# A change to a kernel

A Trainium2 kernel in raw Bass. Each change is traced through the code before it is run; then its result is given, and at the end why.

## The inputs

From the reference program:

~~~python
kernel_name = 'mk_recurrent_d2_jaxref_r8_f7e1cc'
~~~

The reference program's inputs, by name, type and shape:

~~~text
L0_attn_x: float32 [4, 256, 256]
L0_attn_Wq: float32 [256, 256]
L0_attn_Wk: float32 [256, 256]
L0_attn_Wv: float32 [256, 256]
L0_attn_Wo: float32 [256, 256]
L0_ffn_router_weight: float32 [16, 256]
L0_ffn_router_bias: float32 [16]
L0_ffn_gate_up_proj: float32 [16, 256, 512]
L0_ffn_gate_up_proj_bias: float32 [16, 512]
L0_ffn_down_proj: float32 [16, 256, 256]
L0_ffn_down_proj_bias: float32 [16, 256]
L1_attn_Wqk: float32 [256, 256]
L1_attn_bqk: float32 [256]
L1_attn_Wv: float32 [256, 256]
L1_attn_bv: float32 [256]
L1_attn_Wu: float32 [256, 256]
L1_attn_bu: float32 [256]
L1_attn_Wo: float32 [256, 256]
L1_attn_bo: float32 [256]
L1_attn_ln_g: float32 [256]
L1_attn_ln_b: float32 [256]
L1_ffn_router_w: float32 [256, 32]
L1_ffn_w_gate: float32 [32, 256, 96]
L1_ffn_w_up: float32 [32, 256, 96]
L1_ffn_w_down: float32 [32, 96, 256]
L1_ffn_ws_gate: float32 [256, 512]
L1_ffn_ws_up: float32 [256, 512]
L1_ffn_ws_down: float32 [512, 256]
~~~

## The kernel

This version passes the check below. Parts that the changes do not touch are left out, as marked.

~~~python
import concourse.bass as bass
from concourse import mybir
from contextlib import ExitStack
P = 128
D = 256
KD = D // P
TOK = 1024
NTT = TOK // P
TOPK = 4
HEADS, DH = 16, 16
BATCH, SEQ = 4, 256
HALF = 8
MASKED = 1.0e30
E0, F0 = 16, 256
E1, F1 = 32, 96
SH = 512
LIMIT, ALPHA = 7.0, 1.702
EPS = 1e-5
def tiles_needed(experts):
    return TOK * TOPK // P + experts - 1
NT0, NT1 = tiles_needed(E0), tiles_needed(E1)
C_ID, C_IOTA, C_TOK, C_MASK, C_TRI, C_BD, C_COS, C_SIN, C_PMOD, C_END = (
# ... lines 23 to 44 left out
def build_program(nc, x, consts, wqkv0, wo0, wr0, rb0, gub0, dnb0, gu0, dn0,
                  wqvu1, b768, wo1, lnrow, bo1, wr1, gu1, dn1, wsgu, wsdn, out):
    f32, f32r, bf16, i32, u32 = mybir.dt.float32, mybir.dt.float32r, mybir.dt.bfloat16, mybir.dt.int32, mybir.dt.uint32
    ALU, ACT, AX = mybir.AluOpType, mybir.ActivationFunctionType, mybir.AxisListType
    ctx = ExitStack()
    with ctx:
        def sb(name, shape, dt=f32):
            return ctx.enter_context(nc.sbuf_tensor(name, shape, dt))
        def sem(name):
            return ctx.enter_context(nc.semaphore(name))
        xn_dram = [nc.dram_tensor(f"xn_rows{n}", (TOK, D), f32, kind="Internal").ap() for n in (0, 1)]
        ys_dram = [nc.dram_tensor(f"sorted_rows{n}", (nt * P, D), f32, kind="Internal").ap()
                   for n, nt in ((0, NT0), (1, NT1))]
        cst = sb("cst", [P, C_END])
        ident = cst[:, C_ID:C_ID + P]
# ... lines 60 to 64 left out
        tri_bf = sb("tri_bf", [P, P], bf16)
        ones_bf = sb("ones_bf", [P, P], bf16)
        ones_e = sb("ones_e", [P, E1])
        big = sb("experts", [P, E0 * KD * 2 * F0 + E0 * KD * D])
# ... lines 69 to 87 left out
        rb0_sb = sb("rb0", [P, E0])
        gub_bf = sb("gub_bf", [96, 2 * F0], bf16)
        dnb_bf = sb("dnb_bf", [96, D], bf16)
        xr = sb("xr", [P, NTT, D])
# ... lines 92 to 167 left out
        texi = sb("texi", [P, P], i32)
        selc = sb("selc", [96, NT0], bf16)
        bcol = sb("bcol", [P, 4, NT0])
        idx4 = sb("idx4", [P, 2, TOPK], u32)
        stk = sb("stk", [P, 2, 2, SEQ])
        mxs = sb("mxs", [P, 6, 2])
        rec = sb("rec", [P, 2, HALF])
        ps = ctx.enter_context(nc.psum_tensor("ps", [P, 8, 512], f32))
# ... lines 176 to 185 left out
        class Layer:
            def __init__(self, n):
                self.n, self.E, self.F, self.NT = n, (E0, E1)[n], (F0, F1)[n], (NT0, NT1)[n]
                self.KF, self.FP = -(-self.F // P), min(self.F, P)
                self.xnT = (xnT0, xnT1)[n]
# ... lines 191 to 212 left out
                if n == 0:
# ... lines 214 to 217 left out
                    self.u_ready = sem("up_ready")
                else:
                    self.hT_done = sem("hidden_turned")
                    self.hT_ready = sem("hT_ready")
# ... lines 222 to 224 left out
                self.y_done = sem(f"down_done{n}")
                self.y_ready = sem(f"weighted_ready{n}")
                self.y_stored = [sem(f"weighted_stored{n}_{j}") for j in range(4)]
                self.icol4 = sem(f"index_rows{n}")
# ... lines 229 to 234 left out
        L = [Layer(0), Layer(1)]
        (s_rope, s_vst, s_stkT, s_stk, s_sc, s_mx, s_exp, s_pT, s_pTr, s_pTa, s_pv, s_otr, s_oa, s_rec, s_on,
         s_oT, s_oTr, s_wo, s_s, s_fp, s_f, s_fe, s_sil) = map(sem, (
            "rope_done", "v_columns_ready", "stack_turned",
# ... lines 239 to 252 left out
        def ge(eng, s, v):
            if v > 0:
                eng.wait_ge(s, v)
        def run_steps(total, body, stages):
            for u in range(min(lag for lag, _, _ in stages), total + max(lag for lag, _, _ in stages)):
                for lag, every, work in stages:
                    v = u - lag
                    if v % every == 0 and 0 <= v < total:
                        work(v // every, v // every % (body // every))
        def run_tiles(s, stages, rows=()):
            body = 8 if s.n else 4
            def slot4(work):
                return lambda t, j: work(t, t % 4)
            tile_stages = [(lag, every, slot4(work)) for lag, every, work in stages]
            run_steps(s.NT, body, tile_stages + (list(rows) if s.n else []))
        def run_pairs(stages):
            run_steps(BATCH * HEADS // 2, BATCH * HEADS // 2, stages)
        MIXED = (("up", 0), ("up", 1), ("keys", 0), ("up", 2), ("keys", 1), ("queries", 0), ("up", 3), ("keys", 2),
                 ("queries", 1), ("up", 4), ("keys", 3), ("queries", 2), ("up", 5), ("queries", 3))
        block = ctx.enter_context(nc.Block())
        @block.sync
        def _(sp):
# ... lines 275 to 284 left out
            def load_experts0(c):
                e = slice(c * 4, c * 4 + 4)
                sp.dma_start(dn0_sb.rearrange("p (e n) -> p e n", e=E0)[:, e, :], dn0[:, e, :]).then_inc(s_w0, 16)
            load_experts0(0)
            load_experts0(1)
            def store_xn(s):
                for i in range(NTT):
                    sp.wait_ge(s.xn_ready, i + 1)
                    sp.dma_start(xn_dram[s.n][i * P:(i + 1) * P, :], xn[:, i, :]).then_inc(s.xn_stored, 16)
            now = [sp.alloc_register(f"weights_of{j}") for j in range(4)]
            def tile_weights(upto):
                for t in range(upto - 4, upto):
                    tile_weight(t)
            def tile_weight(t):
                if t == 0:
                    sp.wait_ge(L[0].idx_ready, 1)
                if t % 4 == 0:
                    sp.load(now, texi[0:1, t:t + 4])
                e = sp.snap(now[t % 4], min_val=0, max_val=E0 - 1)
                if t >= 4:
                    sp.wait_ge(L[0].gu_done, t - 3)
                sp.dma_start(gw[:, t % 4, :], gu0[:, bass.ds(e, 1), :].rearrange("p o n -> p (o n)")).then_inc(L[0].w_full[t % 4], 16)
            def store_tiles(s):
                rows = ys_dram[s.n].rearrange("(t p) d -> t p d", p=P)
                def store(t, j):
                    sp.wait_ge(s.y_ready, t + 1)
                    sp.dma_start(rows[t], ybuf[:, j, :]).then_inc(s.y_stored[j], 16)
                for t in range(s.NT + 2):
                    if s.n == 0 and t + 4 < s.NT:
                        tile_weight(t + 4)
                    if t >= 2:
                        store(t - 2, (t - 2) % 4)
# ... lines 317 to 327 left out
            store_tiles(L[0])
            sp.wait_ge(L[0].y_done, NT0)
            for c in range(8):
                sp.wait_ge(s_f, c + 3)
# ... lines 332 to 346 left out
        def _(po):
            chain = [0]
            def link(ins):
                chain[0] += 1
                ins.then_inc(s_pool, 1)
                po.wait_ge(s_pool, chain[0])
            def onehots(s):
                for i in range(NTT):
                    po.wait_ge(s.eq_ready, i + 1)
                    eq = eq4[:, i % 4, :, 0:s.NT]
                    po.tensor_tensor(bmat[:, i % 4, :, s.NT:2 * s.NT], eq, wtop[:, i, :].unsqueeze(2).broadcast_to([P, TOPK, s.NT]), ALU.mult)
                    po.tensor_tensor(bmat[:, i % 4, :, 0:s.NT], eq, tokid[:, i:i + 1].unsqueeze(2).broadcast_to([P, TOPK, s.NT]), ALU.mult)\
                      .then_inc(s.ab_ready, 1)
# ... lines 360 to 362 left out
                def gather(t):
                    if t >= 4:
                        po.wait_ge(s.xgT_done, t - 3)
                    po.indirect_dma_start(xg[:, t % 4, :], None, xn_dram[s.n],
                                          bass.IndirectOffsetOnAxis(ap=gidx[:, t:t + 1], axis=0))\
                      .then_inc(s.xg_full[t % 4], 16)
# ... lines 369 to 378 left out
            def rotate(i, tt, n):
# ... lines 380 to 382 left out
                def wide(a, lo, hi):
                    return a[:, :, lo:hi].unsqueeze(2).broadcast_to([P, 2, HEADS, hi - lo])
                po.tensor_tensor(rtmp[:, :, :, 0:half], raw[:, :, :, half:DH], wide(st, 0, half), ALU.mult).then_inc(s_rst, 1)
                po.tensor_tensor(rtmp[:, :, :, half:DH], raw[:, :, :, 0:half], wide(st, half, DH), ALU.mult).then_inc(s_rst, 1)
# ... lines 387 to 391 left out
            def gather_back(s, i, j):
                po.tensor_copy(idx4[:, j, :], slotu[s.n][:, bass.ds(i * TOPK, TOPK)]).then_inc(s.icol4, 1)
                po.wait_ge(s.icol4, i + 1)
                for k in range(TOPK):
                    po.indirect_dma_start(cg[:, j, k, :], None, ys_dram[s.n],
                                          bass.IndirectOffsetOnAxis(ap=idx4[:, j, k:k + 1], axis=0))\
                      .then_inc(s.cg_full[j], 16)
            def tiles_stored(s):
                for j in range(4):
                    po.wait_ge(s.y_stored[j], 16 * ((s.NT - j + 3) // 4))
            link(po.memset(gub_bf[:, :], 0.0))
            link(po.memset(dnb_bf[:, :], 0.0))
            po.wait_ge(s_bias, 96)
            po.wait_ge(s_dve, 1)
            for full, part, n in ((gub_f, gub_bf, 2 * F0), (dnb_f, dnb_bf, D)):
                for j in range(3):
                    rows = slice(32 * j, 32 * j + E0)
# ... lines 409 to 415 left out
            def fetch(b, j):
                if b >= 1:
                    po.wait_ge(s_f, b * 2 + j + 1)
                po.tensor_copy(idx4[:, j, :], slotu[0][:, bass.ds(b * 2 * TOPK + j * TOPK, TOPK)]).then_inc(L[0].icol4, 1)
                po.wait_ge(L[0].icol4, b * 2 + j + 1)
                for k in range(TOPK):
                    po.indirect_dma_start(cg[:, j, k, :], None, ys_dram[0],
                                          bass.IndirectOffsetOnAxis(ap=idx4[:, j, k:k + 1], axis=0)).then_inc(L[0].cg_full[j], 16)
            tiles_stored(L[0])
            for b in range(BATCH):
                fetch(b, 0)
                fetch(b, 1)
# ... lines 428 to 442 left out
        def _(ac):
            ac.wait_ge(s_dve, 1)
            ac.activation(rstd[:, 0:1], ones_e[:, 0:1], ACT.Sqrt)
            def norm_and_turn(s):
                ac.wait_ge(s.ve_ready, 1)
                ac.activation(sd[:, :], sd[:, :], ACT.Sqrt).then_inc(s.sd_ready, 1)
                for i in range(NTT):
                    ac.wait_ge(s.xT_done, i + 1)
                    ac.activation(s.xnT[:, :, i * P:(i + 1) * P],
                                  ps[:, i % 2, 0:D].rearrange("p (k t) -> p k t", k=KD), ACT.Copy)\
                      .then_inc(s.xnT_ready, 1)
            def top_exp(s):
                ac.wait_ge(s.wexp_in, 1)
                ac.activation(wraw[:, :, :], wraw[:, :, :], ACT.Exp).then_inc(s.wexp_out, 1)
            def tiles(s):
                ac.wait_ge(s.idx_ready, 1)
                def turn(t, j):
                    ac.wait_ge(s.xgT_done, t + 1)
                    if t >= 2:
                        ac.wait_ge(s.gu_done, t - 1)
                    ac.activation(xgT[:, j % 2, :, :], ps[:, j % 2, 0:D].rearrange("p (k t) -> p k t", k=KD), ACT.Copy)\
                      .then_inc(s.xgT_ready, 1)
                def gate(t, j):
                    if s.n == 0:
                        ac.wait_ge(s.g_ready, t + 1)
                        ac.activation(sig[:, j % 2, 0:s.F], gbuf[:, j % 2, :], ACT.Sigmoid, scale=ALPHA)\
                          .then_inc(s.sig_ready, 1)
                    else:
                        ac.wait_ge(s.gu_done, t + 1)
                        if t >= 2:
                            ac.wait_ge(s.h_ready, t - 1)
                        ac.activation(sig[:, j % 2, 0:s.F], ps[:, 2 + j % 2, 0:s.F], ACT.Sigmoid)\
                          .then_inc(s.sig_ready, 1)
                def weigh(t, j):
                    ac.wait_ge(s.y_done, t + 1)
                    if t >= 4:
                        ac.wait_ge(s.y_stored[j], (t - j) * 4)
                    ac.activation(ybuf[:, j, :], ps[:, 6 + j % 2, 0:D], ACT.Copy, scale=wtile[:, t:t + 1])\
                      .then_inc(s.y_ready, 1)
                def row_sigmoid(i, j):
                    ac.wait_ge(s_z, i * 3 + 3)
                    if i >= 1:
                        ac.wait_ge(s_rowm, i)
                    ac.activation(rowsig, rows1[:, 1:3, bass.ds(i, 1), :].rearrange("p w o n -> p (w o) n"), ACT.Sigmoid)\
                      .then_inc(s_e, 1)
# ... lines 488 to 491 left out
            def qkv0(i):
                ac.wait_ge(L[0].qkv_done, i + 1)
                b0 = 4 + 2 * (i % 2)
                ac.activation(qk_raw[:, i, :], ps[:, b0, :], ACT.Copy).then_inc(L[0].qkv_read, 1)
                ac.activation(v_rows[:, i, :], ps[:, b0 + 1, 0:D], ACT.Copy).then_inc(L[0].qkv_read, 1)
# ... lines 497 to 501 left out
            def stack(n, j):
                ac.wait_ge(s_stkT, n + 1)
                ac.activation(stk[:, n % 2, :, :], ps[:, 7, :].rearrange("p (w t) -> p w t", w=2), ACT.Copy).then_inc(s_stk, 1)
            def probs(half):
                def work(p, j):
                    h = 2 * p + half
                    ac.wait_ge(s_mx, h * 2 + 2)
                    for tt, cols in ((0, slice(0, P)), (1, slice(P, 3 * P))):
                        ins = ac.activation(pr[h % len(pr)][:, cols], pr[h % len(pr)][:, cols], ACT.Exp,
                                            bias=mxs[:, h % len(pr), tt:tt + 1], scale=-1.0)
                    ins.then_inc(s_exp, 1)
                return work
            def values(half):
                def work(b, j):
                    if b > 0:
                        ac.wait_ge(s_pv, 4 * b + 2 * half - 2)
                    ac.activation(vst[:, half, :, :, 0:DH], v_rows[:, bass.ds(b * 2, 2), HALF * DH * half:HALF * DH * (half + 1)]
                                  .rearrange("p t (h d) -> p t h d", d=DH), ACT.Copy).then_inc(s_vst, 1)
                return work
            def probs_turned_act(p, j):
                ac.wait_ge(s_pT, 2 * p + 2)
                if p >= 4:
                    ac.wait_ge(s_pv, p // 2 - 1)
                ac.activation(prT[2 * p % 8 + 1], ps[:, 5, 0:3 * P], ACT.Copy).then_inc(s_pTa, 1)
            def attended(n, j):
                ac.wait_ge(s_pv, n + 1)
                if n >= 2:
                    ac.wait_ge(s_oa, n // 2)
                ac.activation(otb[:, n % 2 * SEQ:(n % 2 + 1) * SEQ], ps[:, 6, n % 2 * SEQ:(n % 2 + 1) * SEQ], ACT.Copy).then_inc(s_otr, 1)
            def turned0(n, j):
                ac.wait_ge(s_oT, n + 1)
                ac.activation(oTs[:, n % 2, :], ps[:, 7, 0:SEQ], ACT.Copy).then_inc(s_oTr, 1)
            def gate_tanh(b, j):
                ac.wait_ge(s_f, b * 2 + 4)
                ac.activation(ftanh, fsum, ACT.Tanh, scale=0.5).then_inc(s_fe, 1)
            run_pairs([(0, 8, values(0)), (4, 8, values(1)), (-1, 2, stack), (0, 1, probs(0)), (8, 4, turned0), (2, 1, probs_turned_act), (0, 1, probs(1)),
                       (4, 2, attended), (10, 8, gate_tanh)])
            norm_and_turn(L[1])
            def qvu1(i):
                ac.wait_ge(L[1].qkv_done, i + 1)
                b0 = 4 + 2 * (i % 2)
                ac.activation(att[:, 0:6144].rearrange("p (w t n) -> p w t n", w=3, t=NTT)[:, :, i, :],
                              psf[:, b0 * 512:b0 * 512 + 3 * D].rearrange("p (w n) -> p w n", w=3), ACT.Copy)\
                  .then_inc(L[1].qkv_read, 1)
# ... lines 546 to 550 left out
            ac.wait_ge(s_z, 3 * NTT)
            for b in range(BATCH):
                ac.activation(qexp[:, 2 * b:2 * b + 2, :], q1r[:, 2 * b:2 * b + 2, :], ACT.Exp).then_inc(s_qe, 1)
            def shared(n):
                ac.wait_ge(s_shd, n + 1)
                if n >= 2:
                    ac.wait_ge(s_shr, n - 1)
                ac.activation(shs[:, n % 2, :], ps[:, n % 2, :], ACT.Sigmoid).then_inc(s_shsig, 1)
            for what, n in MIXED:
                if what == "up":
                    shared(n)
                elif what == "keys":
                    ac.wait_ge(s_qT1, n + 1)
                    ac.activation(q1T[:, :, n * SEQ:(n + 1) * SEQ], ps[:, 4 + n % 2, :].rearrange("p (g t) -> p g t", g=2), ACT.Copy)\
                      .then_inc(s_qT1r, 1)
                else:
                    ac.wait_ge(s_o1, n + 1)
                    ac.activation(a1r[:, 2 * n:2 * n + 2, :], ps[:, 6 + n % 2, :].rearrange("p (t n) -> p t n", t=2), ACT.Copy)\
# ... lines 569 to 589 left out
        def _(pe):
            now = [pe.alloc_register(f"expert_now{j}") for j in range(4)]
            before = [pe.alloc_register(f"expert_before{j}") for j in range(4)]
            def turn_and_route(s):
                pe.wait_ge(s_cst, 16)
                pe.wait_ge(s_wr if s.n == 0 else s_small1, 32 if s.n == 0 else 48)
                for i in range(NTT + 1):
                    if i < NTT:
                        pe.wait_ge(s.xn_ready, i + 1)
                        if i >= 2:
                            pe.wait_ge(s.xnT_ready, i - 1)
                        for k in range(KD):
                            mm = pe.transpose(ps[:, i % 2, k * P:(k + 1) * P], xn[:, i, k * P:(k + 1) * P], ident)
                        mm.then_inc(s.xT_done, 1)
                    if i >= 1:
                        pe.wait_ge(s.xnT_ready, i)
                        for k in range(KD):
                            mm = pe.matmul(ps[:, 2, (i - 1) * s.E:i * s.E], s.xnT[:, k, (i - 1) * P:i * P],
                                           s.wr[:, k, :], start=(k == 0), stop=(k == KD - 1))
                mm.then_inc(s.logits_done, 1)
            def project(s, i):
                if i == 0:
                    if s.n == 0:
                        pe.wait_ge(s_wqkv, 16)
                    else:
                        pe.wait_ge(s_wqvu1, 16)
                if i >= 2:
                    pe.wait_ge(s.qkv_read, (i - 1) * (2 if s.n == 0 else 1))
                b0 = 4 + 2 * (i % 2)
                for n0, n1 in ((0, 512), (512, 768)):
                    for k in range(KD):
                        mm = pe.matmul(psf[:, b0 * 512 + n0:b0 * 512 + n1], s.xnT[:, k, i * P:(i + 1) * P],
                                       wqkv_sb[:, k, n0:n1], start=(k == 0), stop=(k == KD - 1))
                mm.then_inc(s.qkv_done, 1)
            def rank(s):
                pe.wait_ge(s.m_ready, 1)
                pe.wait_ge(s_cbf, 2)
                cnt = mcnt[:, 0:NTT * s.E].rearrange("p (t e) -> p t e", e=s.E)
                out3 = ps[:, 3, 0:NTT * s.E].rearrange("p (t e) -> p t e", e=s.E)
                pe.matmul(out3, tri_bf[:, :], cnt, start=True, stop=False)
                for j in range(NTT - 1):
                    n = NTT - 1 - j
                    pe.matmul(out3[:, j + 1:NTT, :], ones_bf[:, :], cnt[:, j, :].unsqueeze(1).broadcast_to([P, n, s.E]),
                              start=False, stop=(j == NTT - 2))
                for j in range(NTT):
                    mm = pe.matmul(ps[:, 3, 256:256 + s.E], ones_bf[:, :], cnt[:, j, :], start=(j == 0), stop=(j == NTT - 1))
                mm.then_inc(s.rank_done, 1)
            def tile_experts(s):
                pe.wait_ge(s.m_ready, 2)
                pe.matmul(ps[:, 3, 384:384 + P], texcol[:, :].broadcast_to([P, P]), ident, start=True, stop=True).then_inc(s.rank_done, 1)
            def place(s, i):
                pe.wait_ge(s.ab_ready, i + 1)
                for k in range(TOPK):
                    mm = pe.matmul(ps[:, 2, 0:2 * s.NT], amat[:, i % 4, k, :], bmat[:, i % 4, k, 0:2 * s.NT],
                                   start=(i == 0 and k == 0), stop=(i == NTT - 1 and k == TOPK - 1))
                mm.then_inc(s.ab_used, 1)
            def tiles(s):
                pe.wait_ge(s.idx_ready, 1)
                if s.n == 0:
                    pe.wait_ge(s_w0, 64)
                    pe.wait_ge(s_bsp, 1)
                else:
                    pe.wait_ge(s_w1, 256)
                    pe.wait_ge(s_tab1, 80)
                gu, dn = gu1_sb, (dn0_sb, dn1_sb)[s.n]
                def experts(g, j):
                    if g > 0:
                        for a, b in zip(before, now):
                            pe.reg_mov(a, b)
                    pe.load(now, texi[0:1, g * 4:g * 4 + 4])
                def turn(t, j):
                    pe.wait_ge(s.xg_full[j], (t + (4 - j)) * 4)
                    if t >= 2:
                        pe.wait_ge(s.xgT_ready, t - 1)
                    for k in range(KD):
                        mm = pe.transpose(ps[:, j % 2, k * P:(k + 1) * P], xg[:, j, k * P:(k + 1) * P], ident)
                    mm.then_inc(s.xgT_done, 1)
                def up(t, j):
                    e = pe.snap(now[j], min_val=0, max_val=s.E - 1)
                    if t >= 2:
                        pe.wait_ge(s.u_ready if s.n == 0 else s.h_ready, t - 1)
                    b0, w = 2 + j % 2, 2 * s.F
                    pe.wait_ge(s.xgT_ready, t + 1)
                    if s.n == 0:
                        if t == 1:
                            pe.wait_ge(s.bcol_ready, 1)
                        pe.wait_ge(s.w_full[j], (t + (4 - j)) * 4)
                        for m in range(4):
                            for k in range(KD):
                                mm = pe.matmul(ps[:, b0, m * P:(m + 1) * P], gw[:, j, k * w + m * P:k * w + (m + 1) * P],
                                               xgT[:, j % 2, k, :], start=(k == 0), stop=(k == KD - 1))
                    else:
                        for k in range(KD):
                            mm = pe.matmul(ps[:, b0, 0:w], xgT[:, j % 2, k, :], gu[:, bass.ds(e * (KD * w) + k * w, w)],
                                           start=(k == 0), stop=(k == KD - 1))
                    mm.then_inc(s.gu_done, 1)
                def turn_h(t, j):
                    if t == 0:
                        pe.wait_ge(s.qkv_read, NTT)
                    pe.wait_ge(s.h_ready, t + 1)
                    if t >= 2:
                        pe.wait_ge(s.hT_ready, t - 1)
                    for k in range(s.KF):
                        mm = pe.transpose(ps[0:s.FP, 4 + j % 2, k * P:(k + 1) * P], hbuf[:, j % 2, k * s.FP:(k + 1) * s.FP], ident)
                    mm.then_inc(s.hT_done, 1)
                def down(t, j):
                    e = pe.snap((now if j == 0 else before)[j], min_val=0, max_val=s.E - 1)
                    if t == 0 and s.n == 0:
                        pe.wait_ge(s.qkv_read, 2 * NTT)
                    if t >= 2:
                        pe.wait_ge(s.y_ready, t - 1)
                    if s.n == 0:
                        pe.matmul(ps[:, 6 + j % 2, 0:D], selc[:, t:t + 1].broadcast_to([96, P]), dnb_bf[:, :],
                                  start=True, stop=False)
                    pe.wait_ge(s.h_ready if s.n == 0 else s.hT_ready, t + 1)
                    for k in range(s.KF):
                        mm = pe.matmul(ps[:, 6 + j % 2, 0:D], hT[0:s.FP, j % 2, k, :],
                                       dn[0:s.FP, bass.ds(e * (s.KF * D) + k * D, D)],
                                       start=(s.n == 1 and k == 0), stop=(k == s.KF - 1))
                    mm.then_inc(s.y_done, 1)
                if s.n == 0:
                    for m in range(4):
                        mm = pe.matmul(ps[:, 3, m * NT0:(m + 1) * NT0], gub_bf[:, m * P:(m + 1) * P], selc[:, :], start=True, stop=True)
                    mm.then_inc(s.bcol_done, 1)
                    run_tiles(s, [(0, 1, turn), (1, 1, up), (0, 4, experts), (3, 1, down)])
                else:
                    run_tiles(s, [(0, 1, turn), (1, 1, up), (0, 4, experts), (2, 1, turn_h), (3, 1, down)])
            turn_and_route(L[0])
            project(L[0], 0)
            project(L[0], 1)
            rank(L[0])
            for i in range(2, 4):
                project(L[0], i)
            tile_experts(L[0])
            for i in range(NTT):
                place(L[0], i)
            for i in range(4, NTT):
                project(L[0], i)
            tiles(L[0])
            pe.wait_ge(s_wo0, 16)
            pe.wait_ge(s_rope, NTT)
            def turn_stack(n, j):
                if n == 0:
                    pe.wait_ge(L[0].y_ready, NT0 - 1)
                if n >= 1:
                    pe.wait_ge(s_stk, n)
                if n >= 5 and n % 2 == 1:
                    pe.wait_ge(s_oTr, (n - 3) // 2)
                if n >= 8 and n % 4 == 0:
                    pe.wait_ge(s_s, n // 4 - 1)
                for w in range(2):
                    for tt in range(2):
                        at = (2 * (n // 4) + tt) * 512 + w * D + (n // 2 % 2) * P + (n % 2) * DH
                        mm = pe.transpose(ps[:, 7, (2 * w + tt) * P:(2 * w + tt + 1) * P], att[:, at:at + P], ident)
                mm.then_inc(s_stkT, 1)
            def scores(p, j):
                n = p // 2
                if p % 2 == 0:
                    pe.wait_ge(s_stk, n + 1)
                if p >= 2:
                    pe.wait_ge(s_mx, 4 * p - 4)
                for tt, cols in ((0, slice(0, P)), (1, slice(P, 3 * P))):
                    for r in (p % 2 * 2, p % 2 * 2 + 1):
                        rows = slice(32 * r, 32 * r + DH)
                        mm = pe.matmul(ps[:, r, cols], stk[rows, n % 2, 0, tt * P:(tt + 1) * P],
                                       stk[rows, n % 2, 1, 0:(tt + 1) * P], start=True, stop=True)
                        if tt == 1:
                            mm.then_inc(s_sc, 1)
            def turn_probs(p, j):
                for h in (2 * p, 2 * p + 1):
                    pe.wait_ge(s_exp, h + 1)
                    if p >= 1:
                        pe.wait_ge((s_pTr, s_pTa)[h % 2], p)
                    for n in range(3):
                        mm = pe.transpose(ps[:, 4 + h % 2, n * P:(n + 1) * P], pr[h % len(pr)][:, n * P:(n + 1) * P], ident)
                    mm.then_inc(s_pT, 1)
            def attend(n, j):
                if n == 0:
                    pe.wait_ge(L[0].y_ready, NT0)
                if n % 2 == 0:
                    pe.wait_ge(s_vst, n // 2 + 1)
                pe.wait_ge(s_pTr, 2 * n + 2)
                pe.wait_ge(s_pTa, 2 * n + 2)
                if n >= 1:
                    pe.wait_ge(s_otr, n)
                for tt in range(2):
                    for r in range(4):
                        o = ps[32 * r:32 * r + 32, 6, n % 2 * SEQ + tt * P:(n % 2 + 1) * SEQ]
                        src = prT[n % 2 * 4 + r]
                        mm = pe.matmul(o, vst[:, n // 2 % 2, tt, n % 2 + 2 * r, :], src[:, 0:SEQ] if tt == 0 else src[:, SEQ:3 * P],
                                       start=(tt == 0), stop=(tt == 1))
                mm.then_inc(s_pv, 1)
            def turn_back(m, j):
                pe.wait_ge(s_otr, 2 * m + 2)
                pe.wait_ge(s_stk, min(2 * m + 5, 4 * BATCH))
                if m >= 1:
                    pe.wait_ge(s_oTr, m)
                if m >= 2 and m % 2 == 0:
                    pe.wait_ge(s_s, m // 2)
                for tt in range(2):
                    for q in range(2):
                        rows = ps[:, 7, tt * SEQ:(tt + 1) * SEQ].rearrange("p (r q d) -> p q r d", q=2, d=32)[:, q, :, :]
                        mm = pe.transpose(rows, otb[:, q * SEQ + tt * P:q * SEQ + (tt + 1) * P], ident)
                mm.then_inc(s_oa, 1)
            def turn_rows(m, j):
                pe.wait_ge(s_on, m + 1)
                for tt in range(2):
                    mm = pe.transpose(ps[:, 7, tt * P:(tt + 1) * P], ost[:, tt, :], ident)
                mm.then_inc(s_oT, 1)
            def project0(tt):
                def work(b, j):
                    if tt == 0:
                        pe.wait_ge(s_oTr, b * 2 + 2)
                        pe.wait_ge(s_stk, min(4 * b + 8, 4 * BATCH))
                    for k in range(KD):
                        mm = pe.matmul(ps[:, 7, tt * D:(tt + 1) * D], oTs[:, k, tt * P:(tt + 1) * P], wo0_sb[:, k, :],
                                       start=(k == 0), stop=(k == KD - 1))
                    if tt == 1:
                        mm.then_inc(s_wo, 1)
                return work
            run_pairs([(0, 1, scores), (-1, 2, turn_stack), (2, 1, turn_probs), (4, 2, attend),
                       (7, 4, turn_back), (8, 4, turn_rows), (13, 8, project0(0)), (13, 8, project0(1))])
            pe.wait_ge(s_s, BATCH)
            turn_and_route(L[1])
            project(L[1], 0)
            project(L[1], 1)
            rank(L[1])
            for i in range(2, 5):
                project(L[1], i)
            tile_experts(L[1])
            for i in range(NTT):
                place(L[1], i)
            for i in range(5, NTT):
                project(L[1], i)
            tiles(L[1])
            def shared_up(n):
                h, m = n // 4, n % 4
                if n >= 2:
                    pe.wait_ge(s_shr, n - 1)
                for w in range(2):
                    for k in range(KD):
                        mm = pe.matmul(ps[:, n % 2 + 2 * w, :], wsgu_sb[:, k, w * SH + m * P:w * SH + (m + 1) * P],
                                       L[1].xnT[:, k, h * 512:(h + 1) * 512], start=(k == 0), stop=(k == KD - 1))
                mm.then_inc(s_shd, 1)
            def shared_down(i):
                if i == 0 or i == 4:
                    pe.wait_ge(s_shr, i + 4)
                if i >= 2:
                    pe.wait_ge(L[1].f_ready, i - 1)
                for m in range(4):
                    mm = pe.matmul(ps[:, 4 + i % 2, 0:D], shg[:, i // 4, m, (i % 4) * P:(i % 4 + 1) * P], wsdn_sb[:, m, :],
                                   start=(m == 0), stop=(m == 3))
                mm.then_inc(s_sdn, 1)
            def keys_values(b):
                if b == 0:
                    pe.wait_ge(L[1].y_ready, NT1)
                pe.wait_ge(s_row1, b + 1)
                if b >= 2:
                    pe.wait_ge(s_qT1r, b - 1)
                    pe.wait_ge(s_a1, b - 1)
                    pe.wait_ge(s_bn1, b - 1)
                for g in range(2):
                    for tt in range(2):
                        mm = pe.transpose(ps[:, 4 + b % 2, g * SEQ + tt * P:g * SEQ + (tt + 1) * P],
                                          q1r[:, 2 * b + tt, g * P:(g + 1) * P], ident)
                mm.then_inc(s_qT1, 1)
                for g in range(2):
                    for tt in range(2):
                        i = 2 * b + tt
                        mm = pe.matmul(ps[:, 6 + b % 2, g * P:(g + 1) * P], q1r[:, i, g * P:(g + 1) * P], v1r[:, i, g * P:(g + 1) * P],
                                       start=(tt == 0), stop=(tt == 1))
                mm.then_inc(s_kv, 1)
            def queries(b):
                pe.wait_ge(s_kvr, b + 1)
                pe.wait_ge(s_qT1r, b + 1)
                for tt in range(2):
                    for g in range(2):
                        mm = pe.matmul(ps[:, 6 + b % 2, tt * D + g * P:tt * D + (g + 1) * P],
                                       q1T[:, g, b * SEQ + tt * P:b * SEQ + (tt + 1) * P], kvb[:, b % 2, g, :], start=True, stop=True)
                mm.then_inc(s_o1, 1)
            for what, n in MIXED:
                if what == "up":
                    shared_up(n)
                elif what == "keys":
                    keys_values(n)
                else:
                    queries(n)
            shared_up(6)
            shared_up(7)
            for i in range(NTT + 1):
                if i < NTT:
                    shared_down(i)
                    pe.wait_ge(s_a1n, i + 1)
                    if i >= 2:
                        pe.wait_ge(s_a1Tr, i - 1)
                    for k in range(KD):
                        mm = pe.transpose(ps[:, 6 + i % 2, k * P:(k + 1) * P], a1r[:, i, k * P:(k + 1) * P], ident)
                    mm.then_inc(s_a1T, 1)
                if i >= 1:
                    pe.wait_ge(s_a1Tr, i)
                    if i == 1:
                        pe.wait_ge(s_shr, 8)
                    if i >= 3:
                        pe.wait_ge(s_s1, i - 2)
                    for k in range(KD):
                        mm = pe.matmul(ps[:, (i - 1) % 2, 0:D], a1T[:, (i - 1) % 2, k, :], wo1_sb[:, k, :],
                                       start=(k == 0), stop=(k == KD - 1))
                    mm.then_inc(s_wo1, 1)
        @block.vector
        def _(ve):
            chain = [0]
            def link(ins):
                chain[0] += 1
                ins.then_inc(s_dve, 1)
                ve.wait_ge(s_dve, chain[0])
            def normalise(s):
                if s.n == 0:
                    for i in range(NTT):
                        if i % 4 == 0:
                            ve.wait_ge(s_x[i // 4], 16)
                        ins = ve.bn_stats(bnst[:, i, :], xr[:, i, :])
                    link(ins)
                for i in range(NTT):
                    ins = ve.bn_aggr(mv[:, i, :], bnst[:, i, :])
                link(ins)
                ve.tensor_scalar(sd[:, :], mv[:, :, 1], EPS, None, ALU.add).then_inc(s.ve_ready, 1)
                if s.n == 0:
                    ve.wait_ge(s_cst, 16)
                    for dst, c in ((tri_bf, C_TRI),):
                        ve.tensor_copy(dst[:, :], cst[:, c:c + P]).then_inc(s_cbf, 1)
                ve.wait_ge(s.sd_ready, 1)
                link(ve.reciprocal(rstd[:, :], sd[:, :]))
                for i in range(NTT):
                    ve.tensor_scalar(xn[:, i, :], xr[:, i, :], mv[:, i, 0:1], rstd[:, i:i + 1], ALU.subtract, ALU.mult)\
                      .then_inc(s.xn_ready, 1)
            def route(s):
                E, NT = s.E, s.NT
                lg = lgt[:, 0:NTT * E].rearrange("p (t e) -> p t e", e=E)
                ohv = oh[:, 0:NTT * TOPK * E].rearrange("p (t k e) -> p t k e", t=NTT, e=E) if NTT * TOPK * E <= 1024 else None
                s4 = sl4[:, 0:NTT * TOPK * E].rearrange("p (t k e) -> p t k e", t=NTT, e=E)
                if s.n == 0:
                    ve.wait_ge(s_wr, 32)
                ve.wait_ge(s.logits_done, 1)
                out_l = ps[:, 2, 0:NTT * E].rearrange("p (t e) -> p t e", e=E)
                if s.n == 0:
                    link(ve.tensor_tensor(lg, out_l, rb0_sb[:, :].unsqueeze(1).broadcast_to([P, NTT, E]), ALU.add))
                else:
                    link(ve.tensor_copy(lg, out_l))
                for i in range(NTT):
                    ins = ve.max(top[:, i, :], lg[:, i, :])
                link(ins)
                ve.tensor_tensor(wraw[:, :, :], top[:, :, 0:TOPK], top[:, :, 0:1].broadcast_to([P, NTT, TOPK]), ALU.subtract)\
                  .then_inc(s.wexp_in, 1)
                for i in range(NTT):
                    ins = ve.max_index(topi[:, i, :], top[:, i, :], lg[:, i, :])
                link(ins)
                link(ve.tensor_copy(topf[:, :, :], topi[:, :, 0:TOPK]))
                oh2 = oh[:, 0:NTT * TOPK * E].rearrange("p (n e) -> p n e", e=E)
                link(ve.tensor_tensor(oh2, iota[:, 0:E].unsqueeze(1).broadcast_to([P, NTT * TOPK, E]),
                                      topf[:, :, :].rearrange("p t k -> p (t k)").unsqueeze(2).broadcast_to([P, NTT * TOPK, E]),
                                      ALU.is_equal))
                with nc.allow_low_precision("zeros and ones: a token's four experts differ"):
                    ve.tensor_reduce(mcnt[:, 0:NTT * E].rearrange("p (t e) -> p t e", e=E), ohv.rearrange("p t k e -> p t e k"),
                                     AX.X, ALU.add).then_inc(s.m_ready, 1)
                ve.wait_ge(s.wexp_out, 1)
                link(ve.tensor_reduce(wsum[:, :], wraw[:, :, :], AX.X, ALU.add))
                link(ve.reciprocal(wsum[:, :], wsum[:, :]))
                link(ve.tensor_tensor(wtop[:, :, :], wraw[:, :, :], wsum[:, :].unsqueeze(2).broadcast_to([P, NTT, TOPK]), ALU.mult))
                ve.wait_ge(s.rank_done, 1)
                link(ve.tensor_scalar(nti[:, 0:E], ps[:, 3, 256:256 + E], float(P - 1), None, ALU.add))
                link(ve.tensor_scalar(nti[:, 0:E], nti[:, 0:E], 7, 7, ALU.arith_shift_right, ALU.logical_shift_left))
                link(ve.tensor_copy(nts[:, 0:E], nti[:, 0:E]))
                link(ve.tensor_tensor_scan(enda[:, 0:E], ones_e[:, 0:E], nts[:, 0:E], 0.0, ALU.mult, ALU.add))
                link(ve.tensor_tensor(base[:, 0:E], enda[:, 0:E], nts[:, 0:E], ALU.subtract))
                link(ve.tensor_tensor(lg, ps[:, 3, 0:NTT * E].rearrange("p (t e) -> p t e", e=E),
                                      base[:, 0:E].unsqueeze(1).broadcast_to([P, NTT, E]), ALU.add))
                link(ve.tensor_tensor(s4, ohv, lg.unsqueeze(2).broadcast_to([P, NTT, TOPK, E]), ALU.mult))
                link(ve.tensor_reduce(slotf[:, :], s4.rearrange("p t k e -> p (t k) e"), AX.X, ALU.add))
                ve.tensor_copy(slotu[s.n][:, :], slotf[:, :])
                link(ve.tensor_copy(sloti[:, :], slotf[:, :]))
                ve.tensor_scalar(tq[:, :], sloti[:, :], 7, None, ALU.arith_shift_right)
                link(ve.tensor_scalar(sloti[:, :], sloti[:, :], P - 1, None, ALU.bitwise_and))
                ve.tensor_copy(tqf[:, :], tq[:, :])
                link(ve.tensor_copy(smf[:, :], sloti[:, :]))
                link(ve.tensor_scalar(nts[:, 0:E], enda[:, 0:E], 1.0 / P, tokid[:, 0:1], ALU.mult, ALU.is_le))
                link(ve.tensor_reduce(texcol[:, :], nts[:, 0:E], AX.X, ALU.add))
                ve.tensor_scalar(texcol[:, :], texcol[:, :], float(E - 1), None, ALU.min).then_inc(s.m_ready, 1)
                for i in range(NTT):
                    if i >= 4:
                        ve.wait_ge(s.ab_used, i - 3)
                    pick = slice(i * TOPK, (i + 1) * TOPK)
                    ve.tensor_tensor(amat[:, i % 4, :, :], iota.unsqueeze(1).broadcast_to([P, TOPK, P]),
                                     smf[:, pick].unsqueeze(2).broadcast_to([P, TOPK, P]), ALU.is_equal)
                    ve.tensor_tensor(eq4[:, i % 4, :, 0:NT], iota[:, 0:NT].unsqueeze(1).broadcast_to([P, TOPK, NT]),
                                     tqf[:, pick].unsqueeze(2).broadcast_to([P, TOPK, NT]), ALU.is_equal).then_inc(s.eq_ready, 1)
                ve.wait_ge(s.rank_done, 2)
                ve.tensor_copy(texi[:, :], ps[:, 3, 384:384 + P])
                if s.n == 0:
                    link(ve.tensor_scalar(selc[:, :], ps[0:96, 3, 384:384 + NT], pmod[0:96, :], None, ALU.is_equal))
                ve.wait_ge(s.ab_used, NTT)
                link(ve.tensor_copy(gidx[:, 0:NT], ps[:, 2, 0:NT]))
                ve.tensor_copy(wtile[:, 0:NT], ps[:, 2, NT:2 * NT]).then_inc(s.idx_ready, 1)
            def tiles(s):
                F = s.F
                def gate(t, j):
                    ve.wait_ge(s.gu_done, t + 1)
                    if s.n == 0:
                        gu = ps[:, 2 + j % 2, :].rearrange("p (m t) -> p m t", m=4)
                        g2, u2 = (a[:, j % 2, :].rearrange("p (m t) -> p m t", m=2) for a in (gbuf, ubuf))
                        ve.tensor_scalar(g2[:, 0, :], gu[:, 0, :], bcol[:, 0, t:t + 1], LIMIT, ALU.add, ALU.min)
                        ve.tensor_scalar(g2[:, 1, :], gu[:, 1, :], bcol[:, 1, t:t + 1], LIMIT, ALU.add, ALU.min).then_inc(s.g_ready, 1)
                        ve.tensor_scalar(u2[:, 0, :], gu[:, 2, :], bcol[:, 2, t:t + 1], LIMIT + 1.0, ALU.add, ALU.min)
                        ve.tensor_scalar(u2[:, 1, :], gu[:, 3, :], bcol[:, 3, t:t + 1], LIMIT + 1.0, ALU.add, ALU.min).then_inc(s.u_ready, 1)
                        ve.wait_ge(s.u_ready, t + 1)
                        ve.scalar_tensor_tensor(out=ubuf[:, j % 2, :], in0=ubuf[:, j % 2, :], scalar=1.0 - LIMIT, in1=gbuf[:, j % 2, :],
                                                op0=ALU.max, op1=ALU.mult).then_inc(s.h1_ready, 1)
                        ve.wait_ge(s.h1_ready, t + 1)
                        ve.wait_ge(s.sig_ready, t + 1)
                        if t >= 2:
                            ve.wait_ge(s.y_done, t - 1)
                        ve.tensor_tensor(hT[:, j % 2, :, :], ubuf[:, j % 2, :].rearrange("p (m t) -> p m t", m=2),
                                         sig[:, j % 2, :].rearrange("p (m t) -> p m t", m=2), ALU.mult).then_inc(s.h_ready, 1)
                    else:
                        g, u = ps[:, 2 + j % 2, 0:F], ps[:, 2 + j % 2, F:2 * F]
                        ve.wait_ge(s.sig_ready, t + 1)
# ... lines 1015 to 1019 left out
                def turned(t, j):
                    ve.wait_ge(s.hT_done, t + 1)
                    if t >= 2:
                        ve.wait_ge(s.y_done, t - 1)
                    ve.tensor_copy(hT[0:s.FP, j % 2, 0:s.KF, :],
                                   ps[0:s.FP, 4 + j % 2, 0:s.KF * P].rearrange("p (k t) -> p k t", t=P)).then_inc(s.hT_ready, 1)
                def row_bias(w):
                    def work(i, j):
                        row = rows1[:, w, bass.ds(i, 1), :].rearrange("p o n -> p (o n)")
                        ve.tensor_tensor(row, row, b768_sb[:, w * D:(w + 1) * D], ALU.add).then_inc(s_z, 1)
                    return work
                def row_silu(i, j):
                    ve.wait_ge(s_e, i + 1)
                    vu = rows1[:, 1:3, bass.ds(i, 1), :].rearrange("p w o n -> p (w o) n")
                    ve.tensor_tensor(vu, vu, rowsig, ALU.mult).then_inc(s_rowm, 1)
                if s.n == 1:
                    ve.wait_ge(s.qkv_read, NTT)
                if s.n == 0:
                    ve.wait_ge(s.bcol_done, 1)
                    picked = ps[:, 3, 0:4 * NT0].rearrange("p (m t) -> p m t", m=4)
                    ve.tensor_copy(bcol[:, 0:2, :], picked[:, 0:2, :])
                    link(ve.tensor_scalar(bcol[:, 2:4, :], picked[:, 2:4, :], 1.0, None, ALU.add))
                    ve.engine_nop().then_inc(s.bcol_ready, 1)
                    run_tiles(s, [(1, 1, gate)])
                else:
                    run_tiles(s, [(2, 1, turned), (1, 1, gate)],
                              [(0, 8, row_bias(0)), (1, 8, row_bias(1)), (2, 8, row_bias(2)), (5, 8, row_silu)])
            link(ve.memset(ones_e[:, :], 1.0))
            ve.memset(ones_bf[:, :], 1.0).then_inc(s_cbf, 1)
            normalise(L[0])
            route(L[0])
            tiles(L[0])
            def smallest(p, j):
                for h in (2 * p, 2 * p + 1):
                    ve.wait_ge(s_sc, h + 1)
                    if h >= len(pr):
                        ve.wait_ge(s_pT, h - len(pr) + 1)
                    for tt, cols in ((0, slice(0, P)), (1, slice(P, 3 * P))):
                        ve.tensor_tensor_reduce(out=pr[h % len(pr)][:, cols], in0=ps[:, h % 4, cols], in1=maskz[:, (1 - tt) * P:2 * P],
                                                scale=1.0, scalar=3.0e38, op0=ALU.add, op1=ALU.min,
                                                accum_out=mxs[:, h % len(pr), tt:tt + 1]).then_inc(s_mx, 1)
            def probs_turned(p, j):
                ve.wait_ge(s_pT, 2 * p + 1)
                if p >= 4:
                    ve.wait_ge(s_pv, p // 2 - 1)
                ve.tensor_copy(prT[2 * p % 8], ps[:, 4, 0:3 * P]).then_inc(s_pTr, 1)
            def scale_rows(n, j):
                ve.wait_ge(s_oa, n + 1)
                o = ps[:, 7, :].rearrange("p (t h d) -> p t h d", t=2, d=32)
                ve.reciprocal(rec[:, :, :], o[:, :, :, DH]).then_inc(s_rec, 1)
                ve.wait_ge(s_rec, n + 1)
                ve.tensor_tensor(ost.rearrange("p t (h d) -> p t h d", d=DH), o[:, :, :, 0:DH],
                                 rec[:, :, :].unsqueeze(3).broadcast_to([P, 2, HALF, DH]), ALU.mult).then_inc(s_on, 1)
            def total(j):
                def work(b, _):
                    ve.wait_ge(L[0].cg_full[j], b * 64 + 64)
                    ve.wait_ge(s_f, b * 2 + j + 2)
                    ve.tensor_tensor(csum0.rearrange("p (k n) -> p k n", k=2), cg[:, j, 0:2, :], cg[:, j, 2:4, :], ALU.add)\
                      .then_inc(s_fp, 1)
                    ve.wait_ge(s_fp, b * 2 + j + 1)
                    ve.tensor_tensor(fsum[:, j, :], csum0[:, 0:D], csum0[:, D:2 * D], ALU.add).then_inc(s_f, 1)
                return work
            def gate0(b, j):
                ve.wait_ge(s_fe, b + 1)
                ve.scalar_tensor_tensor(out=fsil, in0=ftanh, scalar=1.0, in1=fsum, op0=ALU.add, op1=ALU.mult).then_inc(s_sil, 1)
            def residual(b, j):
                ve.wait_ge(s_sil, b + 1)
                ve.wait_ge(s_wo, b + 1)
                ve.scalar_tensor_tensor(out=fsil, in0=fsil, scalar=0.5, in1=ps[:, 7, :].rearrange("p (t n) -> p t n", t=2),
                                        op0=ALU.mult, op1=ALU.mult).then_inc(s_s, 1)
            def add_residual(b, j):
                ve.wait_ge(s_s, b + 1)
                rows = xr[:, bass.ds(b * 2, 2), :]
                ve.tensor_tensor(rows, rows, fsil, ALU.add).then_inc(s_x1, 1)
            def row_stats(b, j):
                ve.wait_ge(s_x1, b + 1)
                for tt in range(2):
                    ve.bn_stats(bnst[:, bass.ds(b * 2 + tt, 1), :].rearrange("p o n -> p (o n)"),
                                xr[:, bass.ds(b * 2 + tt, 1), :].rearrange("p o n -> p (o n)")).then_inc(s_x1n, 1)
            ve.sem_inc(s_f, 2)
            run_pairs([(0, 1, smallest), (2, 1, probs_turned), (7, 4, scale_rows), (6, 8, total(0)), (8, 8, total(1)),
                       (11, 8, gate0), (14, 8, residual), (15, 8, add_residual), (15, 8, row_stats)])
            ve.wait_ge(s_x1n, NTT)
# ... lines 1103 to 1105 left out
            def elu(b):
                two = slice(2 * b, 2 * b + 2)
                ve.wait_ge(s_qe, b + 1)
                link(ve.tensor_scalar(qexp[:, two, :], qexp[:, two, :], 1.0, -1.0, ALU.min, ALU.add))
                ve.scalar_tensor_tensor(out=q1r[:, two, :], in0=q1r[:, two, :], scalar=0.0, in1=qexp[:, two, :],
                                        op0=ALU.max, op1=ALU.add).then_inc(s_row1, 1)
            def shared(n):
                ve.wait_ge(s_shsig, n + 1)
                link(ve.tensor_tensor(shs[:, n % 2, :], shs[:, n % 2, :], ps[:, n % 2, :], ALU.mult))
                ve.tensor_tensor(shg[:, n // 4, n % 4, :], shs[:, n % 2, :], ps[:, 2 + n % 2, :], ALU.mult).then_inc(s_shr, 1)
            elu(0)
            elu(1)
            for what, n in MIXED:
                if what == "up":
                    shared(n)
                    if n < 2:
                        elu(n + 2)
                elif what == "keys":
                    ve.wait_ge(s_kv, n + 1)
                    if n >= 2:
                        ve.wait_ge(s_o1, n - 1)
                    ve.tensor_tensor(kvb[:, n % 2, :, :], ps[:, 6 + n % 2, 0:D].rearrange("p (g n) -> p g n", g=2),
                                     bdiag.unsqueeze(1).broadcast_to([P, 2, P]), ALU.mult).then_inc(s_kvr, 1)
                else:
                    ve.wait_ge(s_a1, n + 1)
                    for tt in range(2):
                        ins = ve.bn_stats(bnst[:, 2 * n + tt, :], a1r[:, 2 * n + tt, :])
                    ins.then_inc(s_bn1, 1)
            ve.wait_ge(s_bn1, BATCH)
            for i in range(NTT):
                ins = ve.bn_aggr(mv[:, i, :], bnst[:, i, :])
# ... lines 1137 to 1142 left out
            def mark(ins):
                chain[0] += 1
                ins.then_inc(s_dve, 1)
                return chain[0]
            done = {}
            def affine_scale(i):
                ve.wait_ge(s_a1h, i + 1)
                done["scale", i] = mark(ve.tensor_tensor(a1r[:, i, :], a1r[:, i, :], lng_sb, ALU.mult))
            def affine_shift(i):
                ve.wait_ge(s_dve, done["scale", i])
                done["shift", i] = mark(ve.tensor_tensor(a1r[:, i, :], a1r[:, i, :], lnb_sb[:, :], ALU.add))
            def affine_gate(i):
                ve.wait_ge(s_dve, done["shift", i])
                ve.tensor_tensor(a1r[:, i, :], a1r[:, i, :], u1r[:, i, :], ALU.mult).then_inc(s_a1n, 1)
            def finish_bias(i):
                ve.wait_ge(s_wo1, i + 1)
                ve.tensor_tensor(fbuf[:, i % 2, :], ps[:, i % 2, 0:D], bo1_sb, ALU.add).then_inc(s_s1, 1)
            def finish_gate(i):
                ve.wait_ge(s_s1, i + 1)
                ve.wait_ge(s_gate1, i + 1)
                done["gate", i] = mark(ve.tensor_tensor(fbuf[:, i % 2, :], fbuf[:, i % 2, :], f1r[:, i, :], ALU.mult))
            def finish_add(i):
                ve.wait_ge(s_dve, done["gate", i])
                ve.tensor_tensor(xr[:, i, :], xr[:, i, :], fbuf[:, i % 2, :], ALU.add).then_inc(L[1].g_done, 1)
# ... lines 1167 to 1184 left out
def kernel(**inputs):
# ... lines 1186 to 1189 left out
    def rows(w):
        return np.ascontiguousarray(w.reshape(-1, P, w.shape[-1]).transpose(1, 0, 2))
    def experts(w):
        e, h, n = w.shape
        p = min(h, P)
        return np.ascontiguousarray(w.reshape(e, h // p, p, n).transpose(2, 0, 1, 3).reshape(p, e, -1))
    def apart(w):
        return np.concatenate([w[..., ::2], w[..., 1::2]], axis=-1)
# ... lines 1198 to 1221 left out
    args = [nc.dram_tensor("in_" + k, v.shape, mybir.dt.from_np(v.dtype), kind="ExternalInput").ap() for k, v in arrays.items()]
    args.append(nc.dram_tensor("out", (TOK, D), mybir.dt.float32, kind="ExternalOutput").ap())
    build_program(nc, *args)
    r = run_bass_kernel_spmd(nc, [{"in_" + k: v for k, v in arrays.items()}], core_ids=[0])
    return r.results[0]["out"].reshape(BATCH, SEQ, D)
~~~

## The check

Each version is built for the chip and then run in the instruction-level simulator with its race detector on. The run must end, and the outputs must be finite and agree with the reference within bounds. A version can fail by a data race, a semaphore race, a deadlock, NaN or inf, wrong values, a read of memory that it has not written, or a refusal by the build. The simulator fills memory that was never written with NaN and refuses most reads of bytes that still belong to an earlier tile.

## Change 1, to the kernel above

~~~diff
--- before.py
+++ after.py
@@ -807,8 +807,23 @@
                     if tt == 1:
                         mm.then_inc(s_wo, 1)
                 return work
-            run_pairs([(0, 1, scores), (-1, 2, turn_stack), (2, 1, turn_probs), (4, 2, attend),
+            def stream(bank, count):
+                for _ in range(count):
+                    pe.matmul(ps[:, bank, :], ones_bf[0:96, :], gub_bf[:, 0:512], start=True, stop=True)
+            def stream_first(p, j):
+                if p < 2:
+                    stream(5, 10 - 4 * p)
+                elif p < 4:
+                    pe.wait_ge(L[0].y_ready, NT0)
+                    stream(6, 5)
+            def stream_last(p, j):
+                if p == 0:
+                    pe.wait_ge(s_mx, 2 * BATCH * HEADS)
+                if p < 12:
+                    stream(0, 4)
+            run_pairs([(0, 1, stream_first), (BATCH * HEADS // 2 + 2, 1, stream_last), (0, 1, scores), (-1, 2, turn_stack), (2, 1, turn_probs), (4, 2, attend),
                        (7, 4, turn_back), (8, 4, turn_rows), (13, 8, project0(0)), (13, 8, project0(1))])
+            stream(2, 24)
             pe.wait_ge(s_s, BATCH)
             turn_and_route(L[1])
             project(L[1], 0)
~~~

### Trace

1. The diff, hunk by hunk.
 - `stream(bank, count)`: `count` matmuls into `ps[:, bank, :]`, reading `ones_bf[0:96, :]` and `gub_bf[:, 0:512]`, `start=True, stop=True`, with no increment.
 - `stream_first`: bank 5 for p=0 and p=1; bank 6 for p=2 and p=3 after a wait on `L[0].y_ready`.
 - `stream_last`: a wait on `s_mx`, then bank 0 for p=0 to 11.
 - `run_pairs`: both join the stage list at lags 0 and 34, ahead of `scores`.
 - `stream(2, 24)`: bank 2, before `pe.wait_ge(s_s, BATCH)`.

2. Operand legality. The stationary is [96, 128] bf16 and the moving operand is [96, 512] bf16, since `2 * F0` is 512 and `gub_bf` is declared `[96, 2 * F0]`. Both start at partition 0. The output is [128, 512] fp32, which is 2048 bytes, exactly one bank. The PSUM page of the Trainium skill bounds a matmul output to one bank, and this fits. All operands are legal.

3. Who writes the operands first?
 - `ones_bf`: `ve.memset(ones_bf[:, :], 1.0).then_inc(s_cbf, 1)`; the `tri_bf` copy gives the second increment. PE met `pe.wait_ge(s_cbf, 2)` in `rank(L[0])`, and 2 needs both.
 - `gub_bf`: zeroed over all 96 rows with `link(po.memset(...))`, then filled in rows 32j to 32j+15. The fill's final lines are left out, but `tiles(L[0])` waits on `s_bsp` and immediately reads `gub_bf[:, m * P:(m + 1) * P]` for m=0..3, which is the same 512 columns.
 - Neither name is written again in printed lines, and each is its own `sb` tensor. The reads are of written, finite bytes.

4. Stage arithmetic. `run_steps` runs u from -1 to 32+34-1=65. Every other stage still needs `0 <= v < total`, so the longer range adds no calls to them. `body // every` is 32 for the new stages, so no division by zero. `stream_first` runs at u=0..31 but acts at 0..3: counts 10, 6, 5, 5. `stream_last` acts at u=34..45, 4 each.

5. Bank 5 at u=0 and 1. Who last read it? `project(L[0], i)` with even i writes banks 4 and 5; ACT `qkv0` reads `ps[:, b0 + 1, 0:D]` and increments `qkv_read`, two per i. `down` at t=0 waits `s.qkv_read >= 2 * NTT` = 16, which is all reads of all eight. Layer 0 tiles use banks 0,1 (turn), 2,3 (up) and 6,7 (down), and layer 0 runs no `turn_h`. So nobody is reading bank 5 when the first stream issues. The next use is `turn_probs(0)` at u=2, head 1, bank 5: a TensorE write with the ACT reader `probs_turned_act` waiting on `s_pT >= 2`, which is incremented after the streams. The tensor engine page says matmuls start and complete in program order, so that semaphore covers the earlier stream writes.

6. Bank 6 at u=2 and 3. The last users are `down` for even j and ACT `weigh`, which increments `y_ready`. The wait is for NT0 = 32+15 = 47, which is every `weigh` of layer 0, t=46 included. `attend(0)` comes at u=4 and overwrites with `start=True`; `attended` reads after `s_pv`. No read of bank 6 falls between. Does waiting at u=2 rather than u=4 deadlock? `weigh(46)` sits in ACT's `tiles(L[0])`, ahead of its `run_pairs`; it needs `y_done` 47, already issued by PE, and `y_stored` from SP, whose `store` needs only earlier `y_ready`. It is satisfiable.

7. Bank 0 from u=34. `scores` writes banks 0..3 for p up to 31 (u=31), and DVE `smallest` reads `ps[:, h % 4, cols]`, two `s_mx` increments a head. 64 heads give 128, and the wait is `2 * BATCH * HEADS` = 128. Exactly equal, so it means all reads are complete, from a single producer engine. No other printed user of banks 0..3 exists until `turn_and_route(L[1])`.

8. Can that wait hang at u=34? `smallest(31)`, head 63, needs `s_sc` 64 (PE u=31) and `s_pT >= 63 - len(pr) + 1`. The length of `pr` is unprinted, but `mxs` has 6 slots indexed by it. With 6 the need is 58, given by `turn_probs(28)` at u=30. Even with a length of 1, the need is 63, given by `turn_probs(31)` at u=33.
 DVE work ahead of `smallest(31)` belongs to its u<=30: `residual` b=2 at u=30 needs `s_wo` 3, from PE `project0` at 16+13=29; `scale_rows` n=5 at u=27 needs `s_oa` 6, PE `turn_back(5)` at 20+7=27; `total(0)` b=3 at u=30 needs `s_f` 8, which is 2 plus six earlier totals, and `cg_full`, whose fetch needs `s_f >= 7`.
 ACT up to the exponentials for p=28 needs `s_pv` 13 for `attended(12)`, PE u=28. Everything precedes PE's u=34, so no cycle forms.

9. Row tiles. The PSUM page warns that TensorE writes from different row tiles into one bank are not safe together. `scores` uses 16-row operands at partition 32r into bank r. The bank 0 stream and bank 2 stream follow the `s_mx` wait, by which the scores have completed and been read. Bank 5 and bank 6 neighbours use operands starting at partition 0 over the full array rows, and 96-row into 128-row sequences already share a bank in `down`. Column tiles in `attend` are in-order successors of a stream, and their row tile is the full array.

10. Bank 2 and what follows. `stream(2, 24)` comes after the same `s_mx` wait. Next, `turn_and_route(L[1])` writes bank 0 by transpose and bank 2 logits with `start=(k == 0)`. The skill says such a start clears written bits for the bank and overwrites the addressed columns, so 24 streams leave no residue in the logits columns; `route` reads after `logits_done`, and only `NTT * E` = 256 columns. Later `place` overwrites its columns too, with its first start. ACT reads bank 0 only after `xT_done`, and columns 0:D are rewritten.

11. Accumulation groups. A full-bank start clears written bits, so is any group open in a streamed bank? Bank 5: projections closed. Bank 6: all `down` groups closed, attend not begun. Banks 0 and 2: scores closed. `attend`, `project0` and transposes during u=34..45 use banks 6 and 7 only. None is cut.

12. Weighing. No fault was found. The streams discard their output and add no increment, so no other wait's count shifts. The riskiest access is the bank 0 stream at u=34, in the midst of the pair pipeline; `pe.wait_ge(s_mx, 2 * BATCH * HEADS)` closes it. The forecast is that the version passes.

Verdict before the run: it passes the check (chance of passing: 94 in 100).

### Result

The version passed the check. It also gave the right result on a Trainium2 chip.

## Why change 1 passed

A near version failed with a data race:

~~~text
PsumBankConflict: PSUM bank conflict (core 0): Activation READ(ps) and the earlier PE WRITE(ps) both use PSUM bank 5, partitions 0-31, and nothing orders them: the earlier instruction is PE instruction #779 and engine Activation is only synchronized with PE instructions through #774.
Prior Instruction I-5223 :  PE Matmult out=[dt.float32@ps_set+2560:[[4096, 128], [1, 512]]] in=[dt.bfloat16@gub_bf_set:[[512, 96], [1, 512]], dt.bfloat16@ones_bf_set:[[128, 96], [1, 128]]] start_tensor_calc=True stop_tensor_calc=True tile_size=(128, 128) tile_position=(0, 0) 
[cut]
~~~

From that version to this one:

~~~diff
--- before.py
+++ after.py
@@ -812,6 +812,9 @@
                     pe.matmul(ps[:, bank, :], ones_bf[0:96, :], gub_bf[:, 0:512], start=True, stop=True)
             def stream_first(p, j):
-                if p < 4:
-                    stream(5, 10 if p == 0 else 5)
+                if p < 2:
+                    stream(5, 10 - 4 * p)
+                elif p < 4:
+                    pe.wait_ge(L[0].y_ready, NT0)
+                    stream(6, 5)
             def stream_last(p, j):
                 if p == 0:
~~~

The change could most easily break in bank 5, which ACT starts to read early in the pair pipeline. `turn_probs(0)` runs at u=2 and writes bank 5 for head 1. `probs_turned_act(0)` reads it after `s_pT` reaches 2.

The `stream_first` calls at u=0 and u=1 run in earlier trips than u=2, so they precede that write, and PE order plus `s_pT` cover them. The limit `if p < 2` keeps it so. For p=2 and 3 the stream goes to bank 6 behind `pe.wait_ge(L[0].y_ready, NT0)`. That is 47, so `weigh(46)`, the last bank 6 read of layer 0's `tiles`, is done. The wait in `turn_stack(0)` asks only for 46. `attend(0)` writes bank 6 first at u=4.

The near version streamed into bank 5 for p=2 and 3 too. The p=3 call at u=3 follows `turn_probs(0)` with no wait on `s_pTa`, while ACT may be reading. The message shows this: an ACT read and a PE `gub_bf` matmul, #779, on bank 5, with ACT synchronised only through #774. The message does not name the call, but the wait on `s_pT` covers every stream issued before `turn_probs(0)`, so the blamed matmul can only belong to the p=3 call.

The deciding rule is the PSUM page's: two engines must not touch one bank and quadrant at once.

The trace in hindsight. The forecast was right. Steps 5 and 6 decide it: bank 5 is streamed only before `turn_probs(0)` at u=2, and bank 6 only after `y_ready` 47. Step 12 ranks the bank 0 stream as riskiest; the near run points to bank 5.

One false step, 8: "ACT up to the exponentials for p=28 needs `s_pv` 13 for `attended(12)`". `attended` is listed after both `probs` stages, so at u=28 it follows them; only `attended(11)`, `s_pv` 12, comes before. The conclusion holds.

Step 3 leaned on the unprinted end of the `gub_bf` fill, and step 8 on the unprinted length of `pr`; the pass settles both for this run.

To carry over. When filler matmuls are added to a pipelined stage list, find for each trip whether another engine's read of the same PSUM bank has already been enabled, by comparing stage lag and list position. Each full-bank trip after that point must be ordered behind that read, for instance by a wait on the reader's semaphore, or go to a bank whose readers PE already knows to be finished.
